# A change to a kernel

A Trainium2 kernel in raw Bass. Each change is traced through the code before it is run; then its result is given, and at the end why.

## The inputs

From the reference program:

~~~python
kernel_name = 'mk_vit_tower_cls_d2_tok_img1024_r4_85823e'
~~~

The reference program's inputs, by name, type and shape:

~~~text
x: float32 [8, 256, 64, 2]
cls_tok: float32 [1, 1, 256]
L0_tok_log_dt: float32 [256]
L0_tok_inv_A_real: float32 [256, 64]
L0_tok_A_imag: float32 [256, 64]
L0_tok_B_ri: float32 [256, 64, 2]
L0_attn_W_qkv: float32 [256, 768]
L0_attn_b_qkv: float32 [768]
L0_attn_W_proj: float32 [256, 256]
L0_attn_b_proj: float32 [256]
L0_ffn_Wr: float32 [256, 8]
L0_ffn_W1: float32 [8, 256, 384]
L0_ffn_W2: float32 [8, 384, 256]
L0_ffn_W3: float32 [8, 256, 384]
L1_attn_in_proj_w: float32 [768, 256]
L1_attn_in_proj_b: float32 [768]
L1_attn_out_proj_w: float32 [256, 256]
L1_attn_out_proj_b: float32 [256]
L1_attn_Qp_w: float32 [64, 256]
L1_attn_Qp_b: float32 [64]
L1_attn_Kp_w: float32 [64, 256]
L1_attn_Kp_b: float32 [64]
L1_attn_Vp_w: float32 [256, 256]
L1_attn_Vp_b: float32 [256]
L1_attn_lam: float32 []
L1_attn_ff1_w: float32 [1024, 256]
L1_attn_ff1_b: float32 [1024]
L1_attn_ff2_w: float32 [256, 1024]
L1_attn_ff2_b: float32 [256]
L1_attn_ln1_g: float32 [256]
L1_attn_ln1_b: float32 [256]
L1_attn_ln2_g: float32 [256]
L1_attn_ln2_b: float32 [256]
L1_ffn_w_gate: float32 [704, 256]
L1_ffn_w_up: float32 [704, 256]
L1_ffn_w_down: float32 [256, 704]
~~~

## The kernel

This version passes the check below. Parts that the changes do not touch are left out, as marked.

~~~python
import math
from contextlib import ExitStack
import concourse.bass as bass
from concourse import mybir
ALU = mybir.AluOpType
ACT = mybir.ActivationFunctionType
AX = mybir.AxisListType
F32 = mybir.dt.float32
I32 = mybir.dt.int32
ds = bass.ds
P = 128
BATCH = 8
# ... lines 13 to 23 left out
        self.base, self.before, self.n = 0, 0, 0
    def begin(self):
        self.before, self.n = self.base + self.n, 0
# ... lines 27 to 98 left out
    ps = pb("tk_ps", [P, 8, 512])
# ... lines 100 to 379 left out
def banded_attention(nc, mem, w, loads, sem, sb, pb):
# ... lines 381 to 391 left out
    S = sb("ba_s", [P, 2, 2, TOK])
# ... lines 393 to 397 left out
    pt = sb("ba_pt", [P, 2, 2 * P])
# ... lines 399 to 404 left out
    ps = pb("ba_ps", [P, 8, 512])
    XB, QB, KB, VB, CB, YB = 0, 1, 3, 5, 6, 7
    names = ("xn_ready", "x_ps", "xt_ready", "xc_ready", "q_ps", "k_ps", "qk_sb", "v_ps", "v_sb", "s_ps",
             "s_sb", "max_ready", "e_ready", "pt_ps", "pt_sb", "o_ps", "on_ready", "ot_ps", "ot_sb", "y_ps", "y_free",
# ... lines 409 to 413 left out
    with nc.Block() as block:
# ... lines 415 to 448 left out
        def _(act):
# ... lines 450 to 466 left out
            def body(u, p, first, more):
                act.wait_ge(z["s_ps"], u + 1)
# ... lines 469 to 472 left out
                act.wait_ge(z["max_ready"], u + 1)
                for t in range(2):
                    nc.scalar.activation(E[:, p, t, :], S[:, p, t, :], ACT.Exp, bias=nm[:, p, t:t + 1],
                                         accum_out=sums[:, p, t:t + 1]).then_inc(z["e_ready"], 1)
                act.wait_ge(z["pt_ps"], u + 1)
                nc.scalar.activation(pt[:, :, :], ps[:, KB, :].rearrange("p (c q) -> p c q", c=2), ACT.Copy
# ... lines 479 to 499 left out
        def _(dve):
# ... lines 501 to 503 left out
            normalise(nc, mem, CLS, xnc[:, :]).then_inc(z["xn_ready"], 1)
            def front(u):
                normalise(nc, mem, 2 * u, xn[:, 0, :])
                normalise(nc, mem, 2 * u + 1, xn[:, 1, :]).then_inc(z["xn_ready"], 1)
# ... lines 508 to 513 left out
            def body(u, p, first, more):
# ... lines 515 to 519 left out
                nc.vector.tensor_reduce(nm[:, p, :], S[:, p], AX.X, ALU.max, negate=True
                                        ).then_inc(z["max_ready"], 1)
                if more:
                    values(u + 1)
                dve.wait_ge(z["e_ready"], 2 * u + 2)
# ... lines 525 to 569 left out
        def _(pe):
            pe.wait_ge(z["xn_ready"], 1)
# ... lines 572 to 575 left out
            def front(u, p, first):
                pe.wait_ge(z["xn_ready"], u + 2)
# ... lines 578 to 601 left out
            def body(u, p, first, more):
# ... lines 603 to 608 left out
                last.then_inc(z["s_ps"], 1)
# ... lines 610 to 615 left out
                pe.wait_ge(z["e_ready"], 2 * u + 2)
# ... lines 617 to 620 left out
                last.then_inc(z["pt_ps"], 1)
                pe.wait_ge(z["pt_sb"], u + 1)
                for t in range(2):
                    for c in range(2):
                        last = nc.tensor.matmul(ps[:, VB, t * SEQ:(t + 1) * SEQ], pt[:, c, t * P:(t + 1) * P],
# ... lines 626 to 679 left out
def experts(nc, mem, w, loads, sem, sb, pb):
# ... lines 681 to 707 left out
    sl = sb("ex_sl", [P, 2, WID])
# ... lines 709 to 712 left out
    ps = pb("ex_ps", [P, 8, 512])
    XB, LB = 0, 1
    HB, GB, CB, YB = 0, 2, 4, 5
    names = ("xn_ready", "x_ps", "xs_ready", "xt_ready", "lg_ps", "lg_free", "vst", "pst", "norm_ready",
# ... lines 717 to 722 left out
    with nc.Block() as block:
# ... lines 724 to 843 left out
        def _(dve):
# ... lines 845 to 855 left out
            normalise(nc, mem, 1, xn[:, 1, :]).then_inc(z["xn_ready"], 1)
            def take_high(u):
                high_part(nc.vector, xm[:, :, :], xs[:, :, :]).then_inc(z["xm_ready"], 1)
            with dve.Fori(1, BATCH) as u:
                dve.wait_ge(z["x_ps"], u)
                normalise(nc, mem, 2 * u, xn[:, 0, :])
                normalise(nc, mem, 2 * u + 1, xn[:, 1, :]).then_inc(z["xn_ready"], 1)
# ... lines 863 to 865 left out
            normalise(nc, mem, CLS, xn[:, 0, :]).then_inc(z["xn_ready"], 1)
# ... lines 867 to 965 left out
        def _(pe):
# ... lines 967 to 974 left out
            with pe.Fori(0, BATCH) as u:
                pe.wait_ge(z["xn_ready"], u + 1)
# ... lines 977 to 988 left out
            pe.wait_ge(z["xn_ready"], BATCH + 1)
# ... lines 990 to 1033 left out
                for m in range(KC):
                    cols = slice(j * SEQ + m * P, j * SEQ + (m + 1) * P)
                    last = split_product(nc, ps[:, YB + m, 0:WID], [t[:, p, 2, cols] for t in wsp],
                                         [t[:, i % 3, :] for t in ghl], start=(j == 0), stop=(j == NJ - 1))
                last.then_inc(z["down_ps"], 1)
            def turn_sums(u):
                pe.wait_ge(z["acc_done"], (NE - 1) * BATCH + u + 1)
                if u:
                    pe.wait_ge(z["t_done"], u)
                for t in range(2):
                    for m in range(KC):
                        last = nc.tensor.transpose(ps[:, 7, t * SEQ + m * P:t * SEQ + (m + 1) * P],
                                                   acc[:, u, m, 1 + t * P:1 + (t + 1) * P], ident[:, :])
                last.then_inc(z["t_ps"], 1)
            def body(e, p, first, more):
                for i in range(UNITS):
                    if i + 1 < UNITS:
                        up(e, p, i + 1, first)
                    elif more:
                        up(e + 1, 1 - p, 0, False)
                    down(e, p, i, first)
                    if not more and i % NJ == 0 and i // NJ >= 3:
                        turn_sums(i // NJ - 3)
            up(0, 0, 0, True)
            pipelined(pe, NE, body)
            for u in range(BATCH - 3, BATCH):
                turn_sums(u)
            pe.wait_ge(z["ym_ready"], NE * BATCH)
            for k in range(KC):
                last = nc.tensor.transpose(ps[0:BATCH, YB, k * P:(k + 1) * P], acc[:, :, k, 0], ident[:, :])
            last.then_inc(z["t_ps"], 1)
def fused_attention(nc, mem, w, loads, sem, sb, pb):
    ident, zt = mem["ident"], mem["z"]
    NH, DH, R, KEEP, FILL = 16, 16, 64, 51, 5
    SLOTS = NH + 1
    NC4 = 4
    ROUNDS = -(-KEEP // 8)
    LAST = KEEP - 8 * (ROUNDS - 1)
    W5 = TOK + FILL
    xn = sb("fa_xn", [P, 2, SEQ])
    xnc = sb("fa_xnc", [P, SEQ])
    xTc = sb("fa_xTc", [P, KC, BATCH])
    xT = sb("fa_xT", [P, KC, TOK])
    wqk, bqk = w["qk"], w["bqk"]
    qT = sb("fa_qT", [P, 2, NC4, TOK])
    kT = sb("fa_kT", [P, 2, NC4, TOK])
    kall = sb("fa_kall", [P, BATCH, NC4, TOK])
    qc = sb("fa_qc", [P, NC4, BATCH])
    q2 = sb("fa_q2", [R, TOK])
    q2c = sb("fa_q2c", [R, BATCH])
    k2 = sb("fa_k2", [R, BATCH, TOK])
    v = sb("fa_v", [P, BATCH, 2, 2 * SEQ])
    vc = sb("fa_vc", [P, BATCH, 2 * SEQ])
    E = sb("fa_e", [P, 2, 2, TOK])
    e0 = sb("fa_e0", [P, 2, 2, NH])
    E2 = sb("fa_e2", [P, 2, W5])
    WK = sb("fa_wk", [P, 2, 2, W5])
    top = sb("fa_top", [P, 8])
    rep = sb("fa_rep", [P, 8])
    nm = sb("fa_nm", [P, 2, 2])
    sums = sb("fa_sums", [P, 2, SLOTS, 2])
    kept = sb("fa_kept", [P, 2])
    r2 = sb("fa_r2", [P, 2, 2])
    rs = sb("fa_rs", [P, NH, 2])
    pt = sb("fa_pt", [P, 2, 2, 2 * P])
    cx = sb("fa_cx", [P, 2, SEQ])
    sp_ = sb("fa_sp", [P, 2, SEQ])
    cT = sb("fa_cT", [P, KC, 2 * P])
    sg = sb("fa_sg", [P, 2])
    sbo = sb("fa_sbo", [P, SEQ])
    hm = sb("fa_hm", [P, NC4, NH])
    dm = sb("fa_dm", [P, KC, NH])
    QM = [t[:, :, :, :].rearrange("p a c t -> p (a c t)")[:, 0:2 * BATCH * BATCH * NH].rearrange(
        "p (c b e h) -> p c b e h", c=2, b=BATCH, e=BATCH) for t in (qT, kT)]
    q2m = sb("fa_q2m", [R, BATCH, BATCH])
    ptf = pt[:, :, :, :].rearrange("p a c q -> p (a c q)")
    ptc = ptf[:, 0:3 * P].rearrange("p (c r) -> p c r", c=3)
    pt2c = ptf[:, 3 * P:3 * P + 3 * BATCH].rearrange("p (c b) -> p c b", c=3)
    cc = cx[:, :, :].rearrange("p t n -> p (t n)")[:, 0:KC * BATCH * NH].rearrange(
        "p (m b h) -> p m b h", m=KC, b=BATCH)
# ... lines 1114 to 1120 stand in the diff
             "ptc_ps", "ptc_sb", "oc_ps", "oc_ready", "yc_ps", "dve_go", "pool_go")
    z = {n: sem("fa_" + n) for n in names}
    def image(t, u):
        return t[:, u] if isinstance(u, int) else t[:, ds(u, 1)]
    def f_before(u, s, first=False, more=True):
        finished = sum(f < s for f in FINISH_SLOTS)
        if isinstance(u, int) and u == BATCH:
            return 14 + 14 + 17 * (BATCH - 2) + 3 + finished
        if not more:
            return 17 * u + 11 + finished
        if first:
            return 14 + s - finished
        return 17 * u + 11 + s
    FINISH_SLOTS = (2, 4, 6)
    FRONT = {0: "x", 1: "q0", 3: "q1", 5: "q2", 7: "q3", 8: "k0", 9: "k1", 10: "k2", 11: "v0", 12: "k3",
             13: "v1", 14: "Q", 15: "v2", 16: "K"}
    LATE = (3, 7)
    INITIAL = {name: i for i, name in enumerate(FRONT.values())}
    ROUNDS_AT = {1: (0,), 4: (1,), 5: (2,), 6: (3,), 7: (4,), 8: (5, 6), 9: (7,), 11: (8,), 12: (9, 10),
                 13: (11,), 14: (12, 13)}
    KEPT_AT = {10: 0, 16: 1}
    with nc.Block() as block:
        @block.sync
        def _(sp):
            for dst, src in loads:
                sp.dma_start(dst, src).then_inc(z["fetched"], 16)
            sp.wait_ge(z["fetched"], 16 * len(loads))
        @block.gpsimd
        def _(pool):
            clear_spent(pool, mem)
            s = Steps(pool, z["pst"])
            g = nc.gpsimd
            def step(ins):
                s(ins)
                s.wait()
            reciprocal_deviation(nc, pool, mem, s)
            pool.sem_inc(z["norm_ready"], 1)
            step(g.tensor_scalar(bqk[:, 0:NC4], bqk[:, 0:NC4], 0.25, None, ALU.mult))
            step(g.tensor_scalar(w["bq2"][:, 0:1], w["bq2"][:, 0:1], 0.125, None, ALU.mult))
            pool.sem_inc(z["w_ready"], 1)
            pool.wait_ge(z["sig_ready"], 1)
            step(g.tensor_scalar(sbo[:, :], w["bo"][:, :], sg[:, 0:1], None, ALU.mult))
            pool.sem_inc(z["sbo_ready"], 1)
            def base(u):
                pool.wait_ge(z["xn_ready"], u + 2)
                g.tensor_tensor(zt[:, ds(2 * u, 2), :], xn[:, :, :], bc(sbo[:, :], 1, 2), ALU.add
                                ).then_inc(z["zb_ready"], 1)
            def class_column(u):
                pool.sem_inc(z["pool_go"], 1)
                g.tensor_copy(xT[:, :, 0:1], xTc[:, :, ds(u, 1)]).then_inc(z["xc_ready"], 1)
            def keys(u, p, idx):
                pool.wait_ge(z["f_free"], idx)
                pool.sem_inc(z["pool_go"], 1)
                g.tensor_copy(kall[:, ds(u, 1), :, :], kT[:, p, :, :]).then_inc(z["kall_done"], 1)
            def sparse_sum(u):
                pool.wait_ge(z["sp_ready"], u + 1)
                g.tensor_tensor(zt[:, ds(2 * u, 2), :], zt[:, ds(2 * u, 2), :], sp_[:, :, :], ALU.add
                                ).then_inc(z["zs_done"], 1)
            def body(u, p, first, more):
                for sl in range(SLOTS):
                    if sl == 1 and more:
                        base(u + 1)
                        pool.wait_ge(z["f_free"], f_before(u, 1, first, more))
                        class_column(u + 1)
                    if sl == 5 and not first:
                        sparse_sum(u - 1)
                    if sl == 13 and more:
                        keys(u + 1, 1 - p, f_before(u, 13, first, more))
                    if sl:
                        pool.wait_ge(z["e_ready"], u * SLOTS + sl + 1)
                        if sl == 1 and not first:
                            pool.wait_ge(z["ctx_done"], u)
                        pool.sem_inc(z["pool_go"], 1)
                        g.tensor_copy(e0[:, p, :, sl - 1], E[:, (p + sl) % 2, :, 0]).then_inc(z["e0_done"], 1)
            base(0)
            pool.wait_ge(z["xct_sb"], 1)
            class_column(0)
            keys(0, 0, INITIAL["k3"] + 1)
            step(g.memset(hm[:, :, :], 1.0))
            step(g.affine_select(out=hm[:, :, :], in_=hm[:, :, :], compare_op=ALU.is_ge, fill=0.0, base=0,
# ... lines 1201 to 1205 left out
                                 pattern=[[128, KC], [-16, NH]], channel_multiplier=1))
            step(g.affine_select(out=dm[:, :, :], in_=dm[:, :, :], compare_op=ALU.is_ge, fill=0.0, base=15,
                                 pattern=[[-128, KC], [16, NH]], channel_multiplier=-1))
            step(g.memset(zt[:, CLS, :], 0.0))
            step(g.tensor_tensor(zt[0:BATCH, CLS, :], xnc[0:BATCH, :], sbo[0:BATCH, :], ALU.add))
            pipelined(pool, BATCH, body)
            sparse_sum(BATCH - 1)
            pool.wait_ge(z["e_ready"], BATCH * SLOTS)
            for j in range(2):
                step(g.memset(QM[j], 0.0))
                for b in range(BATCH):
                    step(g.tensor_tensor(QM[j][:, :, b, b, :], bc(qc[:, 2 * j:2 * j + 2, b], 2, NH),
                                         hm[:, 2 * j:2 * j + 2, :], ALU.mult))
            step(g.tensor_tensor(q2m[:, :, :], bc(q2c[:, :], 2, BATCH), mem["eye8"][0:R, :, :], ALU.mult))
            pool.sem_inc(z["qm_ready"], 1)
        @block.scalar
        def _(act):
            cp = nc.scalar.activation
            act.wait_ge(z["norm_ready"], 1)
            cp(sg[:, 1:2], w["lam"][:, :], ACT.Exp, scale=-1.0).then_inc(z["ast"], 1)
            act.wait_ge(z["xct_ps"], 1)
            cp(xTc[:, :, :], ps[:, CB, 0:KC * BATCH].rearrange("p (k b) -> p k b", k=KC), ACT.Copy
               ).then_inc(z["xct_sb"], 1)
            act.wait_ge(z["w_ready"], 1)
            def take_front(u, p, name, before):
                if name[0] == "v":
                    return
                act.wait_ge(z["f_ps"], before + 1)
                src = ps[:, FB, 0:TOK]
                if name == "x":
                    cp(xT[:, :, 1:TOK], ps[:, FB, :].rearrange("p (k t) -> p k t", k=KC), ACT.Copy
                       ).then_inc(z["f_free"], 1)
                elif name[0] == "q":
                    c = int(name[1])
                    cp(qc[:, c, ds(u, 1)], src[:, 0:1], ACT.Identity, bias=bqk[:, c:c + 1], scale=0.25)
                    cp(qT[:, p, c, :], src, ACT.Identity, bias=bqk[:, c:c + 1], scale=0.25
                       ).then_inc(z["f_free"], 1)
                elif name[0] == "k":
                    c = int(name[1])
                    cp(kT[:, p, c, :], src, ACT.Identity, bias=bqk[:, NC4 + c:NC4 + c + 1]
                       ).then_inc(z["f_free"], 1)
                elif name == "Q":
                    cp(q2c[:, ds(u, 1)], src[0:R, 0:1], ACT.Identity, bias=w["bq2"][:, 0:1], scale=0.125)
                    cp(q2[:, :], src[0:R], ACT.Identity, bias=w["bq2"][:, 0:1], scale=0.125
                       ).then_inc(z["f_free"], 1)
                else:
                    cp(k2[:, ds(u, 1), :], src[0:R], ACT.Identity, bias=w["bq2"][:, 1:2]
                       ).then_inc(z["f_free"], 1)
            def turned_context(before):
                act.wait_ge(z["f_ps"], before + 1)
                cp(cT[:, :, :], ps[:, FB, :].rearrange("p (m t) -> p m t", m=KC), ACT.Copy
                   ).then_inc(z["f_free"], 1)
            def take_probs(u, sl, p):
                act.wait_ge(z["pt_ps"], u * SLOTS + sl - 1)
                cp(pt[:, (p + sl) % 2], ps[:, PB + (p + sl) % 2, :].rearrange("p (c q) -> p c q", c=2), ACT.Copy
                   ).then_inc(z["pt_act"], 1)
            def body(u, p, first, more):
                for sl in range(SLOTS):
                    b = f_before(u, sl, first, more)
                    if more and sl in FRONT:
                        if sl == 8 and not first:
                            act.wait_ge(z["kall_done"], u)
                        take_front(u + 1, 1 - p, FRONT[sl], b)
                    if sl == 4 and not first:
                        turned_context(b)
                    n = u * SLOTS + sl
                    act.wait_ge(z["max_ready"], n + 1)
                    par = (p + sl) % 2
                    if sl == 0:
                        if not first:
                            act.wait_ge(z["wk_ready"], u)
                    else:
                        if sl >= 3:
                            act.wait_ge(z["pt_ps"], n - 2)
                            act.wait_ge(z["e0_done"], u * NH + sl - 2)
                        elif not first:
                            act.wait_ge(z["pt_ps"], n - 2 if sl == 2 else n - 2)
                            act.wait_ge(z["e0_done"], u * NH)
                    for t in range(2):
                        dst = E2[:, t, 0:TOK] if sl == 0 else E[:, par, t, :]
# ... lines 1286 to 1297 stand in the diff
               ).then_inc(z["ec_ready"], 1)
            cp(E2[0:BATCH, 0, 0:TOK], ps[0:BATCH, SB + 1, 0:TOK], ACT.Exp, bias=nm[0:BATCH, 0, 1:2],
               accum_out=sums[0:BATCH, 0, 0, 1:2]).then_inc(z["ec_ready"], 1)
            act.wait_ge(z["ptc_ps"], 1)
            cp(ptc[:, 0:2, :], ps[:, PB, 0:2 * P].rearrange("p (c r) -> p c r", c=2), ACT.Copy
               ).then_inc(z["ptc_sb"], 1)
            cp(ptc[0:1, 2, :], ps[0:1, PB, 2 * P:3 * P], ACT.Copy).then_inc(z["ptc_sb"], 1)
            act.wait_ge(z["ptc_ps"], 2)
            cp(pt2c[:, 0:2, :], ps[:, PB + 1, 0:2 * BATCH].rearrange("p (c r) -> p c r", c=2), ACT.Copy
               ).then_inc(z["ptc_sb"], 1)
            cp(pt2c[0:1, 2, :], ps[0:1, PB + 1, 2 * BATCH:3 * BATCH], ACT.Copy).then_inc(z["ptc_sb"], 1)
        @block.vector
        def _(dve):
            tt, ts, stt = nc.vector.tensor_tensor, nc.vector.tensor_scalar, nc.vector.scalar_tensor_tensor
            s = Steps(dve, z["vst"], 0)
            s(nc.vector.memset(rep[:, LAST:8], -1.0))
            s(nc.vector.memset(E2[:, :, TOK:W5], -1.0))
            dve.wait_ge(z["ast"], 1)
            s(ts(sg[:, 0:1], sg[:, 1:2], 1.0, None, ALU.add))
            s.wait()
            s(nc.vector.reciprocal(sg[:, 0:1], sg[:, 0:1]))
            s.wait()
            s(ts(sg[:, 1:2], sg[:, 0:1], -1.0, 1.0, ALU.mult, ALU.add))
            s.wait()
            dve.sem_inc(z["sig_ready"], 1)
            dve.wait_ge(z["norm_ready"], 1)
            normalise(nc, mem, CLS, xnc[:, :]).then_inc(z["xn_ready"], 1)
            def front(u):
                if not isinstance(u, int):
                    dve.wait_ge(z["zb_ready"], u)
                elif u:
                    dve.wait_ge(z["zb_ready"], u)
                normalise(nc, mem, 2 * u, xn[:, 0, :])
                normalise(nc, mem, 2 * u + 1, xn[:, 1, :]).then_inc(z["xn_ready"], 1)
            def values(u, t, before):
                dve.wait_ge(z["f_ps"], before + 1)
                dst = v[:, ds(u, 1), t, :] if t < 2 else vc[:, ds(u, 1), :]
                tt(dst, ps[:, FB, :], w["bv"][:, :], ALU.add).then_inc(z["f_free"], 1)
            def keep_round(r, src, dst, tp, rp):
                dve.sem_inc(z["dve_go"], 1)
                s(nc.vector.max(out=tp, in_=src if r == 0 else dst))
                s.wait()
                if r == ROUNDS - 1:
                    s(nc.vector.tensor_copy(rp[:, 0:LAST], tp[:, 0:LAST]))
                    s.wait()
                    tp = rp
                dve.sem_inc(z["dve_go"], 1)
                s(nc.vector.match_replace(out=dst, in_to_replace=tp, in_values=src if r == 0 else dst,
                                          imm_value=-2.0))
                s.wait()
            def kept_weights(src, dst, total, keptv, rv, om):
                s(stt(dst, dst, -1.5, src, ALU.is_lt, ALU.mult))
                s.wait()
                s(nc.vector.tensor_reduce(keptv, dst, AX.X, ALU.add))
                s.wait()
                s(stt(keptv, total, 1e-9, keptv, ALU.mult, ALU.add))
                s.wait()
                s(nc.vector.reciprocal(keptv, keptv))
                s.wait()
                s(ts(rv, keptv, om, None, ALU.mult))
                s.wait()
            def context(u, p):
                s(nc.vector.reciprocal(rs[:, :, :], sums[:, p, 1:SLOTS, :]))
                s.wait()
                s(ts(rs[:, :, :], rs[:, :, :], sg[:, 0:1], None, ALU.mult))
                dve.wait_ge(z["ctx_ps"], u + 1)
                dve.wait_ge(z["e0_done"], NH * (u + 1))
                heads = [cx[:, t, :].rearrange("p (h d) -> p h d", h=NH) for t in range(2)]
                row = image(vc, u)
                row = (row if isinstance(u, int) else row.rearrange("p a n -> p (a n)"))[:, 0:SEQ]
                row = row.rearrange("p (h d) -> p h d", h=NH)
                for t in range(2):
                    s(tt(heads[t], row, bc(e0[:, p, t, :], 2, DH), ALU.mult))
                s.wait()
                s(tt(cx[:, :, :], cx[:, :, :], ps[:, CB, :].rearrange("p (t n) -> p t n", t=2), ALU.add))
                s.wait()
                dve.sem_inc(z["ctx_done"], 1)
            def scale_context(u, p):
                heads = [cx[:, t, :].rearrange("p (h d) -> p h d", h=NH) for t in range(2)]
                for t in range(2):
                    s(tt(heads[t], heads[t], bc(rs[:, :, t], 2, DH), ALU.mult))
                s.wait()
                dve.sem_inc(z["cx_ready"], 1)
            def sparse(u, p, before):
                dve.wait_ge(z["f_ps"], before + 1)
                for t in range(2):
                    s(stt(sp_[:, t, :], vc[:, ds(u, 1), SEQ:2 * SEQ], WK[:, p, t, 0:1],
                          ps[:, FB, t * SEQ:(t + 1) * SEQ], ALU.mult, ALU.add))
                s.wait()
                dve.sem_inc(z["f_free"], 1)
            def scale_sparse(u, p):
                for t in range(2):
                    s(ts(sp_[:, t, :], sp_[:, t, :], r2[:, p, t:t + 1], None, ALU.mult))
                s.wait()
                dve.sem_inc(z["sp_ready"], 1)
            def add_dense(u, before):
                dve.wait_ge(z["f_ps"], before + 1)
                dve.wait_ge(z["zs_done"], u + 1)
                s(tt(zt[:, ds(2 * u, 2), :], zt[:, ds(2 * u, 2), :],
                     ps[:, FB, :].rearrange("p (t d) -> p t d", t=2), ALU.add))
                s.wait()
                dve.sem_inc(z["f_free"], 1)
            def statistics(u):
# ... lines 1401 to 1410 stand in the diff
                s.per = FINISH + ROUND_STEPS
                s.unit(u)
                if not first:
                    s.base = s.base - FINISH
                for sl in range(SLOTS):
                    b = f_before(u, sl, first, more)
                    n = u * SLOTS + sl
                    if sl == 0 and more:
                        front(u + 1)
                    if not first and sl == 3:
                        sparse(u - 1, 1 - p, f_before(u, 2, first, more))
                    if not first and sl == 7:
                        add_dense(u - 1, f_before(u, 6, first, more))
                    dve.wait_ge(z["s_ps"], n + 1)
# ... lines 1425 to 1432 stand in the diff
                        if sl == 2:
                            context(u - 1, 1 - p)
                        if sl == 3:
                            scale_context(u - 1, 1 - p)
                        if sl == 4:
                            scale_sparse(u - 1, 1 - p)
                        if sl == 9:
                            statistics(u - 1)
                    if sl == 1:
                        dve.wait_ge(z["e_ready"], u * SLOTS + 1)
                    for t, r in (divmod(r, ROUNDS) for r in ROUNDS_AT.get(sl, ())):
                        keep_round(r, E2[:, t, :], WK[:, p, t, :], top[:, :], rep[:, :])
                    if sl in KEPT_AT:
                        t = KEPT_AT[sl]
                        kept_weights(E2[:, t, 0:TOK], WK[:, p, t, 0:TOK], sums[:, p, 0, t:t + 1], kept[:, t:t + 1],
                                     r2[:, p, t:t + 1], sg[:, 1:2])
                        if t:
                            dve.sem_inc(z["wk_ready"], 1)
                if first:
                    assert s.n == ROUND_STEPS, (s.n, ROUND_STEPS)
                else:
                    s.end()
            front(0)
            for t in range(3):
                values(0, t, INITIAL["v" + str(t)])
            s.begin()
# ... lines 1459 to 1465 stand in the diff
            scale_sparse(BATCH - 1, 1)
            add_dense(BATCH - 1, f_before(BATCH, 6))
            statistics(BATCH - 1)
            B8 = slice(0, BATCH)
            dve.wait_ge(z["sc_ps"], 1)
            s(nc.vector.tensor_reduce(nm[:, 0, 0:1], ps[:, SB, 0:TOK], AX.X, ALU.max, negate=True))
            dve.wait_ge(z["s2c_ps"], 1)
            s(nc.vector.tensor_reduce(nm[B8, 0, 1:2], ps[B8, SB + 1, 0:TOK], AX.X, ALU.max, negate=True))
            s.wait()
            dve.sem_inc(z["mc_ready"], 1)
            dve.wait_ge(z["ec_ready"], 1)
            s(nc.vector.reciprocal(rs[:, 0, 0:1], sums[:, 0, 0, 0:1]))
            s.wait()
            s(ts(E[:, 0, 0, :], E[:, 0, 0, :], rs[:, 0, 0:1], None, ALU.mult))
            s.wait()
            dve.sem_inc(z["pc_ready"], 1)
            dve.wait_ge(z["ec_ready"], 2)
            for r in range(ROUNDS):
                keep_round(r, E2[B8, 0, :], WK[B8, 0, 0, :], top[B8, :], rep[B8, :])
            kept_weights(E2[B8, 0, 0:TOK], WK[B8, 0, 0, 0:TOK], sums[B8, 0, 0, 1:2], kept[B8, 0:1], r2[B8, 0, 0:1],
                         sg[B8, 1:2])
            s(ts(WK[B8, 0, 0, 0:TOK], WK[B8, 0, 0, 0:TOK], r2[B8, 0, 0:1], None, ALU.mult))
            s.wait()
            dve.sem_inc(z["p2c_ready"], 1)
            dve.wait_ge(z["oc_ps"], 1)
            for b in range(BATCH):
                s(tt(cc[:, :, b, :], ps[:, SB + 2, 0:KC * BATCH * NH].rearrange(
                    "p (m b h) -> p m b h", m=KC, b=BATCH)[:, :, b, :], dm[:, :, :], ALU.mult))
            s.wait()
            s(nc.vector.tensor_reduce(oc[:, 0], cc, AX.X, ALU.add))
            s.wait()
            s(ts(oc[:, 0], oc[:, 0], sg[:, 0:1], None, ALU.mult))
            s(nc.vector.tensor_copy(oc[:, 1], ps[:, SB + 3, 0:KC * BATCH].rearrange("p (m b) -> p m b", m=KC)))
            s.wait()
            dve.sem_inc(z["oc_ready"], 1)
            dve.wait_ge(z["yc_ps"], 1)
            for j in range(2):
                s(tt(zt[B8, CLS, :], zt[B8, CLS, :], ps[B8, CB + j, 0:SEQ], ALU.add))
                s.wait()
            s(nc.vector.bn_stats(mem["bn"][:, CLS, :], zt[:, CLS, :]))
            s.wait()
            aggregate(nc, mem)
        @block.tensor
        def _(pe):
            mm = nc.tensor.matmul
            pe.wait_ge(z["xn_ready"], 1)
            for k in range(KC):
                last = nc.tensor.transpose(ps[:, CB, k * BATCH:(k + 1) * BATCH], xnc[0:BATCH, k * P:(k + 1) * P],
                                           ident[0:BATCH, 0:BATCH])
            last.then_inc(z["xct_ps"], 1)
            def front_step(u, name, before):
                if not isinstance(before, int) or before:
                    pe.wait_ge(z["f_free"], before)
                if name == "x":
                    pe.wait_ge(z["xn_ready"], u + 2)
                    for k in range(KC):
                        for t in range(2):
                            last = nc.tensor.transpose(ps[:, FB, k * 2 * P + t * P:k * 2 * P + (t + 1) * P],
                                                       xn[:, t, k * P:(k + 1) * P], ident[:, :])
                elif name[0] in "qkQK":
                    if name == "q0":
                        pe.wait_ge(z["xc_ready"], u + 1)
                        pe.wait_ge(z["w_ready"], 1)
                    for k in range(KC):
                        if name[0] in "qk":
                            c = int(name[1]) + (NC4 if name[0] == "k" else 0)
                            lhs = wqk[:, k, c * P:(c + 1) * P]
                        else:
                            lhs = w["qk2"][:, k, (R if name == "K" else 0):(R if name == "K" else 0) + R]
                        last = mm(ps[0:lhs.shape[1], FB, 0:TOK], lhs, xT[:, k, :], start=(k == 0),
                                  stop=(k == KC - 1))
                else:
                    t = int(name[1])
                    for k in range(KC):
                        lhs = xT[:, k, 1 + t * P:1 + (t + 1) * P] if t < 2 else xT[:, k, 0:1].broadcast_to([P, P])
                        last = mm(ps[:, FB, :], lhs, w["v"][:, k, :], start=(k == 0), stop=(k == KC - 1))
                last.then_inc(z["f_ps"], 1)
            def scores(u, sl, p, first):
                par = (p + sl) % 2
                n = u * SLOTS + sl
                if sl == 0:
                    pe.wait_ge(z["f_free"], f_before(u, 0, first, True))
                if sl >= 2 or not first:
                    pe.wait_ge(z["e_ready"], n - 1)
                for t in range(2):
                    cols = slice(1 + t * P, 1 + (t + 1) * P)
                    if sl == 0:
                        last = mm(ps[:, SB + 2 * par + t, 0:TOK], q2[:, cols],
                                  k2[:, u] if isinstance(u, int) else k2[:, ds(u, 1), :], start=True, stop=True)
                    else:
                        c, j = divmod(sl - 1, 4)
                        rows = slice(32 * j, 32 * j + DH)
                        last = mm(ps[:, SB + 2 * par + t, 0:TOK], qT[rows, p, c, cols], kT[rows, p, c, :],
# ... lines 1559 to 1570 stand in the diff
                if sl == 1:
                    pe.wait_ge(z["wk_ready"], u)
                else:
                    pe.wait_ge(z["e_ready"], n)
                if not (isinstance(u, int) and u == 0 and sl < 4):
                    probs_taken(u, sl - 2)
                for c in range(2):
                    for t in range(2):
                        cols = slice(1 + c * P, 1 + (c + 1) * P)
                        src = WK[:, 1 - p, t, cols] if sl == 1 else E[:, 1 - par, t, cols]
                        last = nc.tensor.transpose(ps[:, PB + par, (c * 2 + t) * P:(c * 2 + t + 1) * P], src,
                                                   ident[:, :])
                last.then_inc(z["pt_ps"], 1)
            def weighted(u, sl, p, before=None):
                par = (p + sl - 1) % 2
                n = u * SLOTS + sl
                probs_taken(u, sl - 1)
                if sl == 2:
                    pe.wait_ge(z["f_free"], before)
                if sl == 3 and not (isinstance(u, int) and u == 0):
                    pe.wait_ge(z["ctx_done"], u)
                img, hd = (u - 1, sl + 14) if sl < 3 else (u, sl - 3)
                for t in range(2):
                    for c in range(2):
                        cols = slice(SEQ, 2 * SEQ) if sl == 2 else slice(hd * DH, (hd + 1) * DH)
                        rhs = v[:, img, c, cols] if isinstance(img, int) else v[:, ds(img, 1), c, cols]
                        dst = (ps[:, FB, t * SEQ:(t + 1) * SEQ] if sl == 2 else
                               ps[:, CB, t * SEQ + hd * DH:t * SEQ + (hd + 1) * DH])
                        last = mm(dst, pt[:, par, c, t * P:(t + 1) * P], rhs, start=(c == 0), stop=(c == 1))
                if sl == 2:
                    last.then_inc(z["f_ps"], 1)
                elif sl == 1:
                    last.then_inc(z["ctx_ps"], 1)
            def turn_context(u, before):
                pe.wait_ge(z["cx_ready"], u + 1)
                pe.wait_ge(z["f_free"], before)
                for m in range(KC):
                    for t in range(2):
                        last = nc.tensor.transpose(ps[:, FB, (m * 2 + t) * P:(m * 2 + t + 1) * P],
                                                   cx[:, t, m * P:(m + 1) * P], ident[:, :])
                last.then_inc(z["f_ps"], 1)
            def project(before):
                pe.wait_ge(z["f_free"], before)
                for t in range(2):
                    for m in range(KC):
                        last = mm(ps[:, FB, t * SEQ:(t + 1) * SEQ], cT[:, m, t * P:(t + 1) * P], w["o"][:, m, :],
                                  start=(m == 0), stop=(m == KC - 1))
                last.then_inc(z["f_ps"], 1)
            def body(u, p, first, more):
                for sl in range(SLOTS):
                    b = f_before(u, sl, first, more)
                    scores(u, sl, p, first)
                    if more and sl in FRONT and sl not in LATE:
                        front_step(u + 1, FRONT[sl], b)
                    if not first or sl >= 2:
                        turn_probs(u, sl, p)
                    if not first or sl >= 3:
                        weighted(u, sl, p, b)
                    if more and sl in LATE:
                        front_step(u + 1, FRONT[sl], b)
                    if not first and sl == 4:
                        turn_context(u - 1, b)
                    if not first and sl == 6:
                        project(b)
            for i, name in enumerate(FRONT.values()):
                front_step(0, name, i)
            pipelined(pe, BATCH, body)
            turn_probs(BATCH, 0, 0)
            weighted(BATCH, 0, 0)
            turn_probs(BATCH, 1, 0)
            weighted(BATCH, 1, 0)
            weighted(BATCH, 2, 0, f_before(BATCH, 2))
            turn_context(BATCH - 1, f_before(BATCH, 4))
            project(f_before(BATCH, 6))
            pe.wait_ge(z["qm_ready"], 1)
            pe.wait_ge(z["kall_done"], BATCH)
            pe.wait_ge(z["e_ready"], BATCH * SLOTS)
            for b in range(BATCH):
                for c in range(NC4):
                    last = mm(ps[:, SB, 0:TOK], QM[c // 2][:, c % 2, b].rearrange("p b h -> p (b h)"), kall[:, b, c, :],
# ... lines 1651 to 1656 left out
            for rows, src, bank, name in ((P, E[:, 0, 0, :], PB, "pc_ready"),
                                          (BATCH, WK[0:BATCH, 0, 0, :], PB + 1, "p2c_ready")):
# ... lines 1659 to 1694 left out
    ps = pb("ff_ps", [P, 8, 512])
# ... lines 1696 to 1900 left out
    sl = sb("qf_sl", [P, HI])
# ... lines 1902 to 1908 left out
    ps = pb("qf_ps", [P, 8, 512])
# ... lines 1910 to 2243 left out
~~~

## The check

Each version is built for the chip and then run in the instruction-level simulator with its race detector on. The run must end, and the outputs must be finite and agree with the reference within bounds. A version can fail by a data race, a semaphore race, a deadlock, NaN or inf, wrong values, a read of memory that it has not written, or a refusal by the build. The simulator fills memory that was never written with NaN and refuses most reads of bytes that still belong to an earlier tile. The race detector takes semaphore waits and drains, with what follows from them, as order. Queue order serves between TensorE's matmuls and transposes, except in the row-tile case below; on another engine it does not order a compute instruction's write after an earlier compute instruction's read, whatever the distance. It also counts as data races, when nothing orders them, two engines on one PSUM bank and 32-partition quadrant, reads included; two matmuls from different row tiles of one tiling mode into one bank and quadrant; and two Pool instructions in which different Q7 cores both read or both write the same 16 partitions, the cores being counted from each operand's start partition. A wait on an engine's compute instruction covers its earlier compute instructions. Most reads of SBUF or PSUM bytes last written under another tensor's name are refused, padding included.

## Change 1, to the kernel above

~~~diff
--- before.py
+++ after.py
@@ -1114,7 +1114,7 @@
     oc = sb("fa_oc", [P, 2, KC, BATCH])
     ps = pb("fa_ps", [P, 8, 512])
     SB, PB, CB, FB = 0, 4, 6, 7
-    names = ("xn_ready", "zb_ready", "s_ps", "max_ready", "e_ready", "e0_done", "pt_ps", "pt_act", "pt_dve", "ctx_ps",
+    names = ("xn_ready", "zb_ready", "s_ps", "max_ready", "e_ready", "e0_done", "pt_ps", "pt_act", "ctx_ps",
              "ctx_done", "f_ps", "f_free", "cx_ready", "sp_ready", "zs_done", "vst", "pst", "ast", "norm_ready",
              "xct_ps", "xct_sb", "xc_ready", "kall_done", "fetched", "w_ready", "sig_ready", "sbo_ready",
              "rounds", "wk_ready", "qm_ready", "sc_ps", "s2c_ps", "mc_ready", "ec_ready", "pc_ready", "p2c_ready",
@@ -1286,12 +1286,13 @@
                         last = cp(dst, ps[:, SB + 2 * par + t, 0:TOK], ACT.Exp, bias=nm[:, par, t:t + 1],
                                   accum_out=sums[:, p, sl, t:t + 1])
                     last.then_inc(z["e_ready"], 1)
-                    if sl % 2 == 0 and not (first and sl < 2):
+                    if not (first and sl < 2):
                         take_probs(u, sl, p)
             for i, name in enumerate(FRONT.values()):
                 take_front(0, 0, name, i)
             pipelined(act, BATCH, body)
             take_probs(BATCH, 0, 0)
+            take_probs(BATCH, 1, 0)
             turned_context(f_before(BATCH, 4))
             act.wait_ge(z["mc_ready"], 1)
             cp(E[:, 0, 0, :], ps[:, SB, 0:TOK], ACT.Exp, bias=nm[:, 0, 0:1], accum_out=sums[:, 0, 0, 0:1]
@@ -1401,10 +1402,6 @@
                 for t in range(2):
                     s(nc.vector.bn_stats(mem["bn"][:, ds(2 * u + t, 1), :], zt[:, ds(2 * u + t, 1), :]))
                 s.wait()
-            def take_probs(u, sl, p):
-                dve.wait_ge(z["pt_ps"], u * SLOTS + sl - 1)
-                nc.vector.tensor_copy(pt[:, (p + sl) % 2], ps[:, PB + (p + sl) % 2, :].rearrange(
-                    "p (c q) -> p c q", c=2)).then_inc(z["pt_dve"], 1)
             FINISH = 14
             ROUND_STEPS = 2 * (2 * ROUNDS + 1) + 10
             def body(u, p, first, more):
@@ -1425,8 +1422,6 @@
                     par = (p + sl) % 2
                     nc.vector.tensor_reduce(nm[:, par, :], ps[:, SB + 2 * par:SB + 2 * par + 2, 0:TOK], AX.X,
                                             ALU.max, negate=True).then_inc(z["max_ready"], 1)
-                    if sl % 2 == 1 and not (first and sl < 2):
-                        take_probs(u, sl, p)
                     if more and FRONT.get(sl, "")[:1] == "v":
                         values(u + 1, int(FRONT[sl][1]), b)
                     if not first:
@@ -1459,7 +1454,6 @@
             pipelined(dve, BATCH, body)
             s.after(BATCH)
             s.base -= FINISH
-            take_probs(BATCH, 1, 0)
             context(BATCH - 1, 1)
             scale_context(BATCH - 1, 1)
             sparse(BATCH - 1, 1, f_before(BATCH, 2))
@@ -1559,12 +1553,7 @@
                                   start=True, stop=True)
                 last.then_inc(z["s_ps"], 1)
             def probs_taken(u, sl):
-                if sl < 0:
-                    u, sl = u - 1, sl + SLOTS
-                if sl % 2 == 0:
-                    pe.wait_ge(z["pt_act"], (SLOTS + 1) // 2 * u + sl // 2)
-                else:
-                    pe.wait_ge(z["pt_dve"], SLOTS // 2 * u + (sl - 1) // 2)
+                pe.wait_ge(z["pt_act"], SLOTS * u + sl - 1)
             def turn_probs(u, sl, p):
                 par = (p + sl) % 2
                 n = u * SLOTS + sl
~~~

### Trace

1. Hunks in diff order.
 - Names: `"pt_dve"` leaves the semaphore list.
 - Scalar body: `if not (first and sl < 2)` runs `take_probs` in every slot, so both PSUM banks `PB` and `PB+1` (4 and 5) and both halves of `pt` are handled here, with `pt_act`.
 - Scalar tail: `take_probs(BATCH, 1, 0)` is added, touching bank 5, `pt[:, 1]` and `pt_act`.
 - Vector: the helper `take_probs` goes, with its `dve.wait_ge(z["pt_ps"], ...)`, its `tensor_copy` and its `pt_dve` increment.
 - Vector body: the odd-slot call goes.
 - Vector tail: `take_probs(BATCH, 1, 0)` goes from in front of `context(BATCH - 1, 1)`.
 - Tensor: `probs_taken` becomes one wait, `pt_act >= SLOTS * u + sl - 1`.

2. The count on `pt_act`. Image 0 takes slots 2 to 16, which is 15 increments. Each later image adds 17, and the tail adds 2.
 After (0,2) the value is 1, and the formula gives 0 + 2 - 1 = 1. After (1,0) it is 16, and 17 + 0 - 1 = 16. After (4,9) it is 15 + 3*17 + 10 = 76, and 68 + 9 - 1 = 76. At the end it is 15 + 7*17 + 2 = 136, and `probs_taken(8, 1)` asks for 136 + 1 - 1 = 136.
 A negative slot, `probs_taken(u, -2)`, gives 17u - 3. For (u-1, 15) the formula gives 17(u-1) + 14, the same number. The count is right.

3. Does the scalar queue now wait on something that needs its own later work? In slot sl it issues the exponentials and increments `e_ready` to n + 1, then waits `pt_ps >= n - 1`, which is `turn_probs(u, sl)`.
 That transpose waits `e_ready >= n`, already reached, or `wk_ready >= u` at slot 1, which the scalar queue itself waited for in slot 0. It also waits for `probs_taken(u, sl - 2)`, two slots back.
 Ahead of it on the tensor queue stand `scores(u, sl)`, with `e_ready >= n - 1`, and `weighted(u, sl - 1)`, which needs the copy of slot sl - 2.
 At slot 3 the late `front_step` follows `weighted(u, 3)`, which needs the copy of slot 2 and `ctx_done >= u`. The first ended the scalar's slot 2; the second comes from the vector's slot 2. At slot 4 `turned_context` needs `turn_context`, which sits behind `weighted(u, 4)` and so behind the copy of slot 3, also earlier. No cycle appears.

4. Buffers on the scalar side. `take_probs(u, sl)` overwrites `pt[(p+sl)%2]`, last read by `weighted(u, sl-1)`. That matmul precedes `turn_probs(u, sl)` on the tensor queue, where matmuls complete in program order according to the Trainium skill's TensorE page, so `pt_ps >= n - 1` covers it.
 The bank `PB + par` is rewritten only after `probs_taken(u, sl - 2)`. ScalarE reading PSUM in fp32 and writing SBUF is legal.

5. The removed vector code carried a wait on `pt_ps`. In the loop, what did it cover?
 - `context(u-1, 1-p)` at slot 2 starts with `reciprocal(rs, sums[:, p, 1:SLOTS, :])`, which reads the scalar engine's `accum_out` of image u-1, slots 1 to 16. The vector queue has passed `dve.wait_ge(z["e_ready"], u * SLOTS + 1)` at slot 1. That value covers image u-1 slot 16, so the read is ordered.
 - `keep_round` at slot 1 rewrites `WK[:, p]`, last transposed at (u-1, 1). The later `s_ps` waits cover that transpose.
 - `nm[:, par]` is rewritten after `s_ps >= n + 1`, and `scores` had waited `e_ready >= n - 1`, so the exponential two slots back is done.

6. The same question at the tail. Before the change, `take_probs(BATCH, 1, 0)` waited `pt_ps >= 8*17 + 1 - 1 = 136`. That reaches `turn_probs(8, 1)`, which follows `turn_probs(8, 0)` with its `e_ready >= 136`. All exponentials of image 7 were therefore behind that wait.
 After the change the vector queue goes from `s.after(BATCH)` and `s.base -= FINISH` straight into `context(7, 1)`. Its first line is `s(nc.vector.reciprocal(rs[:, :, :], sums[:, p, 1:SLOTS, :]))` with p = 1, and `dve.wait_ge(z["ctx_ps"], u + 1)` comes only after it.

7. Does another wait close it? The vector queue's last waits on other engines in trip u = 7 are these.
 - Slot 16: `s_ps >= 17*7 + 16 + 1 = 136`. `scores(7, 16)` has n = 135 and waits `e_ready >= 134`, which covers flat slots 0 to 133, that is image 7 up to slot 14.
 - Slot 1: `e_ready >= 120`, earlier still.
 - Slots 3 and 7: `f_ps` and `zs_done` for image 6, earlier still.
 With `more` false there is no `front` or `values`. `kept_weights` at slot 16 waits only through `s`, built on `z["vst"]`, which in the printed vector code only vector work increments. The body of `Steps` is left out, but `vst` has no scalar-engine increment in what is printed.

8. So the exponentials of (7, 15) and (7, 16) are unordered with the reciprocal. The scalar lines write `accum_out=sums[:, p, sl, t:t + 1]` with p = 1 and sl = 15 or 16, and the reciprocal reads `sums[:, 1, 1:17, :]`, the same bytes.
 For slot 16 the exponential even starts from the vector's own `max_ready` increment, after which nothing returns to the vector queue. `kept_weights` in between only spends time. The Trainium skill's overview says engines run in parallel and synchronize only through semaphores, so elapsed time is no order.

9. Remaining tail places. `cx` is written after `ctx_ps >= 8`, and `weighted(8, 1)` waits for `probs_taken(8, 0)` = 135, reached by the scalar tail. The read of `e0` follows `e0_done >= 128`. `sparse` waits `f_ps`, behind `weighted(8, 2)` and the value 136. These stay ordered, but all come after the reciprocal.

10. Weighing. The new counting and the scalar queue's order hold, and no hang is found. The lost `pt_ps >= 136` was the only path from the last two exponentials to the `sums` read in the final `context`. The missing order does not depend on the schedule, so the detector should report the vector read of `sums[:, 1, 15:17, :]` against the scalar `accum_out` writes. The data may well be right in time, but the forecast is a data race.

Verdict before the run: it fails with a data race (chance of passing: 4 in 100).

### Result

The version failed with a data race.

~~~text
RaceCondition: Single-core race (core 0)
READ(fa_sums) without proper synchronization with prior op WRITE(fa_sums) which is Activation instruction #1166, but this READ is only synchronized with Activation instructions through #1165.
Prior Instruction I-8625 : ACT Activation wait:S[fa_e0_done]>=125 out=[dt.float32@fa_e_set:[[1028, 128], [1, 257]], dt.float32@fa_sums_set+64:[[68, 128], [1, 1]]] in=[dt.float32@fa_ps_set:[[4096, 128], [1, 257]], dt.float32@fa_nm_set:[[4, 128], [1, 1]], 1, 0] func=ActivationFunctionType.Exp 
Current Instruction I-9859 : DVE Reciprocal out=[dt.float32@fa_rs_set:[[32, 128], [1, 32]]] in=[dt.float32@fa_sums_set+36:[[68, 128], [1, 32]]]  update:S[fa_vst]++1
~~~

## Trying a fix

Steps 6 to 8 found this fault. `fa_sums_set+64` is `sums[:, 1, 15, 0]`, and the wait `fa_e0_done>=125` is 112 + 13, so Activation #1166 belongs to (7, 15). The DVE Reciprocal at `+36` needs `e_ready` at 136 first, which the loop supplies at slot 1.

~~~diff
--- before.py
+++ after.py
@@ -1455,4 +1455,5 @@
             s.after(BATCH)
             s.base -= FINISH
+            dve.wait_ge(z["e_ready"], BATCH * SLOTS)
             context(BATCH - 1, 1)
             scale_context(BATCH - 1, 1)
~~~

`e_ready` rises once per slot and ends at 8 * 17 = 136, after the second exponential of (7, 16), so the wait covers both late slots of `sums`. Those exponentials need `max_ready` at 136, already given in the vector's slot 16, and nothing from the vector tail, so no cycle arises. The remaining risk is a second order that the removed `pt_ps` waits also carried; recounting the loop and tail finds none. Chance of passing: 94 in 100.

The patched version passed the check.

The run confirms that the patch clears the report, though the patched version was not run on a chip. It cures the fault and gives up no part of the change: the `reciprocal` must wait for slot 16 anyway. The cause's "which the loop supplies at slot 1" holds for earlier images only: that wait, `u * SLOTS + 1`, reaches at most 120, and 136 comes from the added tail wait.

## Why change 1 failed

In the passing kernel the vector tail's own `pt_ps >= 136` stood in front of `context(BATCH - 1, 1)`; the transposes behind it had passed `e_ready >= 136`, so all the exponentials were done. The rule, from the check and the Trainium skill's overview, is that only semaphore waits and drains, with what follows from them, order a read on one engine after a write on another. A chip is exposed too, since the overview calls unsynced access to the same memory a real hazard. Whether stale sums would be read there is not run.

The trace in hindsight. The forecast was right. Steps 6 and 7 decided it: the lost `pt_ps` 136, and the remaining `s_ps` 136, which leads no further than `e_ready` 134, flat slots 0 to 133, and the copy of slot 14 that `weighted(7, 15)` awaited as `pt_act` 132. Step 7's list leaves out slot 2's `ctx_ps >= 7` and `e0_done >= 112`, both about image 6, so its conclusion stands. The unseen body of `Steps`, flagged in step 7, evidently gave no order on the scalar engine. The patched version keeps the single `pt_act` counter and the scalar tail copies, and its pass agrees with steps 2 to 4 finding no fault there.

To carry over. When work moves from one engine to another, list each wait that leaves with it and count, especially in the tail after the loop, which later reads and writes on the old engine were ordered only through that wait.
